# Decoder layer with bidirectional state-space scan, attention and top-1 expert routing

A Trainium2 kernel in raw Bass, and a series of changes to it. Each change is traced through the code, then its result is given.

The kernel runs one decoder layer as five hand-ordered instruction streams (sync, gpsimd, scalar, tensor, vector) over eight batches of 128 tokens. A Python list, `plan`, gives most PSUM results a bank, and for these per-bank `full` and `read` counters order the fill by the tensor engine, the copy-out and the next fill. After the scan and attention, tokens are routed in the two batch groups of `ROUTES`: gate logits come from the transposed residuals in `rawT`, while `x2` holds the normalized rows that gpsimd scatters into `d_slots` by indirect DMA. The slots are loaded into `xe` under the semaphores `xe_in`, each expert runs two products around a Relu, and a last norm is applied per tile. Rows normalized without an expert are stored first, and the expert rows are scattered over them afterwards.

## The inputs

The reference program's inputs, by name, type and shape:

~~~text
x: float32 [8, 128, 128]
ctx_1024: float32 [8, 128, 128]
L0_attn_in_proj_w: float32 [512, 128]
L0_attn_conv_w: float32 [256, 1, 4]
L0_attn_conv_bias: float32 [256]
L0_attn_x_proj_w: float32 [40, 256]
L0_attn_dt_proj_w: float32 [256, 8]
L0_attn_dt_proj_bias: float32 [256]
L0_attn_A_log: float32 [256, 16]
L0_attn_D_skip: float32 [256]
L0_attn_convb_w: float32 [256, 1, 4]
L0_attn_convb_bias: float32 [256]
L0_attn_x_proj_b_w: float32 [40, 256]
L0_attn_dt_proj_b_w: float32 [256, 8]
L0_attn_dt_proj_b_bias: float32 [256]
L0_attn_A_b_log: float32 [256, 16]
L0_attn_D_b_skip: float32 [256]
L0_attn_out_proj_w: float32 [128, 256]
L0_xattn_Wq: float32 [128, 128]
L0_xattn_Wk: float32 [128, 128]
L0_xattn_Wv: float32 [128, 128]
L0_xattn_Wo: float32 [128, 128]
L0_ffn_gate_w: float32 [128, 8]
L0_ffn_w1: float32 [8, 128, 512]
L0_ffn_w2: float32 [8, 512, 128]
~~~

## The kernel

This version passes the check below. Parts that the changes do not touch are left out, as marked.

~~~python
from contextlib import ExitStack
import concourse.bass as bass
from concourse import mybir
F32 = mybir.dt.float32
BF16 = mybir.dt.bfloat16
U32 = mybir.dt.uint32
ALU = mybir.AluOpType
ACT = mybir.ActivationFunctionType
AX = mybir.AxisListType
P = 128
BANK = 512
EPS = 1e-5
def decoder_layer_kernel(nc, x, ctx_1024, in_proj_w, conv_w, conv_bias, x_proj_w, dt_proj_w, dt_proj_bias,
                         A_log, D_skip, convb_w, convb_bias, x_proj_b_w, dt_proj_b_w, dt_proj_b_bias,
                         A_b_log, D_b_skip, out_proj_w, Wq, Wk, Wv, Wo, gate_w, w1, w2, out):
    B, S, D = x.shape
    T = B * S
    TH = T // 2
    HB = B // 2
    DI = in_proj_w.shape[0] // 2
    NH = DI // P
    N = A_log.shape[1]
    R = dt_proj_w.shape[1]
    K = conv_w.shape[2]
    PAD = K - 1
    SP = S + 2 * PAD
    QUAD = 32
    B0, C0 = QUAD - N, 2 * QUAD - N
    XM = 3 * QUAD + R + 1
    VB = 2
    PAIRS = (B - VB) // 2
    RING = 4
    STEPS = 2 * N
    DA_BANKS, HT_BANK, Y_BANK = 3, 3, 5
    HEADS = 16
    DH = D // HEADS
    GH = 4
    CH = 8
    PARTS = {"A": (0, 2), "B": (2, 4), "C": (4, 8)}
    ROUTES = ((0, B // 2 + 1), (B // 2 + 1, B))
    E = gate_w.shape[1]
    F = w1.shape[2]
    FC = F // P
    CAP = 160
    EXTRA = CAP - P
    PER_B = P // EXTRA
    SLOTS = E * CAP
    ST = SLOTS // P
    ROW = D + 2
    SCALE = float(DH) ** -0.5
    assert S == P and D == P and TH == BANK and NH == 2 and CH * S == 2 * BANK
    d_slots = nc.dram_tensor("dispatched_tokens", (SLOTS, ROW), F32).ap()
    out_rows = out.rearrange("b s d -> (b s) d")
    d_b = nc.dram_tensor("b_rows", (2, N, T), F32).ap()
    with ExitStack() as ctx:
        def sb(name, shape, dt=F32):
            return ctx.enter_context(nc.sbuf_tensor(name, shape, dt))
        def sem(name):
            return ctx.enter_context(nc.semaphore(name))
        bank = ctx.enter_context(nc.psum_tensor("bank", [P, 8, BANK], F32))
# ... lines 61 to 158 left out
        def col(vec, h):
            return vec_cols[:, NH * vec + h:NH * vec + h + 1]
# ... lines 161 to 182 left out
        slots_ok, zero_ok = sem("slots_ok"), sem("zero_ok")
        dispatched = [sem("first_batches_dispatched")] + [sem(f"batch{b}_dispatched") for b in range(B // 2, B)]
        LOADS = ((E, ST), (0, 1), (1, 2), (2, 4), (4, E))
        xe_in = [sem(f"xe_in{k}") for k in range(len(LOADS))]
        alone_ok, alone_out, stored = sem("alone_ok"), sem("alone_out"), sem("stored")
        token_ok, tile_var_ok = sem("token_ok"), sem("tile_var_ok")
        tile_std_ok, tile_ok = sem("tile_std_ok"), sem("tile_ok")
        centre_ok, std_ok = sem("centre_ok"), sem("std_ok")
        DONE = [j for e in range(E) for j in ((e, E + e // PER_B) if e % PER_B == PER_B - 1 else (e,))]
        plan = [("xT0", 0), ("xT1", 1), ("winT", 2), ("wkT0", 3), ("xi0", 5), ("xi1", 6), ("xproj", 7), ("dtw", 2)]
        plan += [("u0_0", 0), ("wkT1", 4), ("u0_1", 1), ("x0_0", 5), ("x0_1", 6), ("qkv", 3), ("woutT", 4)]
        plan += [(f"d0{h}{th}", 2 * h + th) for h in range(NH) for th in range(2)]
        plan += [("u1_0", 4), ("u1_1", 5), ("z00", 6), ("z01", 7), ("z10", 0), ("z11", 1)]
        plan += [("x1_0", 2), ("x1_1", 3), ("c0", 0), ("d100", 5), ("d101", 6), ("d110", 7), ("d111", 4), ("c1", 1), ("skip", 3)]
        plan += [("ctxT0", 5), ("ctxT1", 6), ("k0", 5), ("k1", 6)]
        scan_from = len(plan)
        plan += [(f"y{p}", Y_BANK + p) for p in range(PAIRS)]
        plan += [("yTA", 0), ("oA", 1), ("yTB", 2), ("oB", 1), ("x1TA", 0), ("v0", 5), ("qA", 2), ("centred", 6)]
        plan += [("s0", 0, 2), ("s1", 2, 2), ("yTC0", 7), ("yTC1", 6)]
        BETWEEN = {1: [("x1TB", 6), ("oC", 7), ("qB", 6)], 3: [("v1", 7)], 4: [("x1TC", 7)], 5: [("qC", 7)]}
        for i in range(2 * B):
            if 1 <= i < 2 * B - 1:
                plan += [(f"s{i + 1}", 2 * ((i + 1) % 2), 2)]
            plan += BETWEEN.get(i, [])
            if i % 2 == 1 and i >= 5:
                plan += [(f"avq{i // 2 - 2}", 7)]
            if i % 2 == 0 and i >= 6:
                plan += [(f"oT{i // 2 - 3}", 7)]
            if i >= 1:
                plan += [(f"pT{i - 1}", 4, 2)]
            if i % 2 == 0 and i >= 2:
                plan += [(f"av{i // 2 - 1}", 6)]
            if i % 2 == 0 and i >= 6:
                plan += [(f"wo{i // 2 - 3}", 7)]
        plan += [("raw0", 0), ("logits0", 1), (f"oT{B - 3}", 7), (f"pT{2 * B - 1}", 4, 2), (f"av{B - 1}", 6), ("count0", 2), ("raw4", 3)]
        plan += [(f"avq{B - 2}", 3), (f"avq{B - 1}", 0), (f"wo{B - 3}", 7), (f"oT{B - 2}", 1), (f"oT{B - 1}", 2)]
        plan += [(f"wo{B - 2}", 3), (f"wo{B - 1}", 4), ("raw1", 5), ("raw2", 6), ("logits1", 1), ("count1", 2)]
        plan += [("xeX", 5), ("xeT0", 0), ("xeT1", 7)]
        for e in range(E + 2):
            plan += [(f"h{e}", 1 + 2 * (e % 2), 2)] if e < E else []
            plan += [(f"xeT{e + 2}", 0)] if e < E - 2 else []
            plan += [(f"eoT{e - 1}", 5)] if 1 <= e <= E else []
            plan += [(f"eo{DONE[n]}", 6 + n % 2) for n in range(len(DONE)) if DONE[n] == e - 2 or DONE[n] >= E and DONE[n - 1] == e - 2]
        where, before, holder, uses = {}, {}, [None] * 8, [0] * 8
        for n, (name, i, *width) in enumerate(plan):
            if n == scan_from:
                held_at_scan, holder = list(holder), [None] * Y_BANK + holder[Y_BANK:]
# ... lines 230 to 233 left out
            for k in banks:
                holder[k] = name
        def wait_read(eng, name):
            i, n = where[name]
            eng.wait_ge(read[i], n + 1)
        def to_fill(pe, name):
            for old in before[name]:
                wait_read(pe, old)
            return bank[:, where[name][0], :]
        def filled(name, last):
            last.then_inc(full[where[name][0]], 1)
        def to_read(eng, name):
            i, n = where[name]
            eng.wait_ge(full[i], n + 1)
            return bank[:, i, :]
        def was_read(name, last):
            last.then_inc(read[where[name][0]], 1)
        TILES = [(h, q) for q in range(2) for h in range(NH)]
        def half(th):
            return slice(TH * th, TH * th + TH)
        def group(g):
            return slice(HB * g, HB * g + HB)
        def tiles(ap, n):
            return ap.rearrange("p (a c) -> p a c", a=n)
        def hT(g, b):
            return bank[:, HT_BANK + (b // 2) % 2, DI * (b % 2):DI * (b % 2) + DI]
        def scans_of(g, h):
            return 4 * g + 2 + h + 1
        def pairs_of(g, b):
            return HB * g + b // 2 + 1
        def sums_of(g, b):
            return VB * g + b + 1
        def parts_of(g, b):
            return (B - VB) * g + b - VB + 1
        def adds_of(g, p):
            return PAIRS * g + p + 1
        def load_tiles(eng, k):
            tile = slice(*LOADS[k])
            d_xe = d_slots.rearrange("(j p) d -> p j d", p=P)
            eng.dma_start(xe[:, tile, :], d_xe[:, tile, :]).then_inc(xe_in[k], 16)
        block = ctx.enter_context(nc.Block())
        @block.sync
        def _(sp):
            sp.dma_start(x_tok[:, :, :], x.rearrange("b s d -> s b d")).then_inc(x_in, 16)
            sp.dma_start(win, in_proj_w.rearrange("(c p) d -> p c d", p=P)).then_inc(win_in, 16)
            for dr in range(2):
                sp.dma_start(cw[:, dr, :, :],
                             mamba_in[dr][0].rearrange("(h p) a k -> p h (a k)", p=P)).then_inc(conv_w_in, 16)
            for dr in range(2):
                _, cb, xp, _, _, _, dsk = mamba_in[dr]
                for v, vec in ((dr, cb), (2 + dr, dsk)):
                    sp.dma_start(vec_rows[NH * v:NH * v + NH, :],
                                 vec.rearrange("(h p) -> h p", p=P)).then_inc(small_in, 16)
                sp.dma_start(xproj[:, dr, :], xp).then_inc(small_in, 16)
            sp.dma_start(wout, out_proj_w).then_inc(wout_in, 16)
            for n, w in enumerate((Wq, Wk, Wv, Wo)):
                sp.dma_start(wqkvo[:, n, :], w).then_inc(attn_w_in, 16)
            sp.dma_start(ctx_tok[:, :, :], ctx_1024.rearrange("b s d -> s b d")).then_inc(ctx_in, 16)
            sp.dma_start(gate[:, :], gate_w).then_inc(moe_w_in, 16)
            sp.dma_start(w1_sb[:, :, :], w1.rearrange("e d f -> d e f")).then_inc(moe_w_in, 16)
            sp.dma_start(w2_sb[:, :, :, :], w2.rearrange("e (c p) d -> p e c d", p=P)).then_inc(moe_w_in, 16)
            sp.wait_ge(consts_ok, 1)
            sp.dma_start(d_slots.rearrange("(j p) d -> p j d", p=P),
                         zeros[:, :].unsqueeze(1).to_broadcast([P, ST, ROW])).then_inc(zero_ok, 16)
            for g in range(STEPS):
                dr, n = g // N, g % N
                if g in (0, RING):
                    now = g // RING
                    for th in range(2):
                        wait_read(sp, f"x{now}_{th}")
                    sp.dma_start(d_b[now], rows[B0:B0 + N, now, :]).then_inc(b_rows_out, 16)
                if n == 0:
                    sp.wait_ge(b_rows_out, 16 * (dr + 1))
                if g >= RING:
                    sp.wait_ge(dBx_ok, NH * (g - RING) + NH)
                sp.dma_start(b_bc[:, g % RING, :], d_b[dr, n:n + 1, :].to_broadcast([P, T])).then_inc(b_in[g % RING], 16)
            sp.wait_ge(dispatched[0], 16 * HB)
            for k in range(1, HB + 1):
                sp.wait_ge(dispatched[k], 16)
            for k in (1, 3, 4):
                load_tiles(sp, k)
            sp.wait_ge(alone_ok, B)
            sp.dma_start(out.rearrange("b s d -> s b d"), y_alone).then_inc(alone_out, 16)
            sp.wait_ge(alone_out, 16)
            sp.wait_ge(stored, 16 * ST)
        @block.gpsimd
        def _(gp):
            steps = [0]
            def link(ins):
                steps[0] += 1
                ins.then_inc(pool, 1)
                gp.wait_ge(pool, steps[0])
# ... lines 326 to 360 left out
            def add_log_1(h):
                for th in range(2):
                    wait_read(gp, f"d1{h}{th}")
                gp.wait_ge(log_ok, NH + h + 1)
                gp.tensor_tensor(delta[:, 1, h, :], delta[:, 1, h, :], soft[1][h][1], ALU.add).then_inc(delta_ok, 1)
            def weigh_u1(h):
                gp.wait_ge(delta_ok, NH + h + 1)
                gp.tensor_tensor(du[:, 1, h, :], delta[:, 1, h, :], uT[:, 1, h, :], ALU.mult).then_inc(du_ok, 1)
# ... lines 369 to 385 left out
            def rstd_of(norm, g, first, last):
                gp.wait_ge(var_ok, B * norm + last)
                link(gp.tensor_scalar(rstd[:, first:last], moments[:, first:last, 1], EPS, None, ALU.add))
                gp.tensor_tensor(rstd[:, first:last], rstd[:, first:last], neg_half[:, first:last],
                                 ALU.pow).then_inc(rstd_ok, 1)
            gp.wait_ge(dA_ok, 4 * STEPS)
            gp.memset(v_pad[:, :, :, DH + 1:32], 0.0).then_inc(v_zero, 1)
            gp.memset(v_pad[:, :, :, DH:DH + 1], 1.0).then_inc(v_zero, 1)
            for g, name in enumerate("ABC"):
                rstd_of(0, g, *PARTS[name])
            gp.iota(x2[:, :, D + 1:ROW], pattern=[[-S, B], [0, 1]], base=T, channel_multiplier=-1,
                    allow_small_or_imprecise_dtypes=True).then_inc(token_ok, 1)
            rstd_of(1, 0, *ROUTES[0])
            gp.wait_ge(zero_ok, 16)
            gp.wait_ge(token_ok, 1)
            for g, (first, last) in enumerate(ROUTES):
                gp.wait_ge(slots_ok, 2 * (g + 1))
                for b in range(first, last):
                    if b == 3:
                        rstd_of(1, 1, *ROUTES[1])
                    gp.wait_ge(x2_ok, b + 1)
                    gp.indirect_dma_start(d_slots, bass.IndirectOffsetOnAxis(slot_u[:, b:b + 1], 0), x2[:, b, :], None,
                                          bounds_check=SLOTS - 1, oob_is_err=False).then_inc(dispatched[max(b - HB + 1, 0)], 16)
            for k in range(len(LOADS)):
                gp.wait_ge(xe_in[k], 16)
            gp.tensor_scalar(token_u[:, :], xe[:, :, D + 1], -1.0, float(T), ALU.mult, ALU.add).then_inc(token_ok, 1)
            gp.wait_ge(token_ok, 2)
            gp.wait_ge(alone_out, 16)
            for n, j in enumerate(DONE):
                gp.wait_ge(tile_ok, n + 1)
                gp.indirect_dma_start(out_rows, bass.IndirectOffsetOnAxis(token_u[:, j:j + 1], 0), y_tile[:, j, :],
                                      None, bounds_check=T - 1, oob_is_err=False).then_inc(stored, 16)
        @block.scalar
        def _(sc):
            def evacuate(name, dst, rearranged=lambda ap: ap, func=ACT.Copy, **how):
                was_read(name, sc.activation(dst, rearranged(to_read(sc, name)), func, **how))
            evacuate("xT1", xT[:, group(1), PAD:PAD + S], lambda ap: tiles(ap, HB))
            evacuate("winT", winT[:, :, :], lambda ap: tiles(ap, 2 * NH))
            evacuate("wkT0", wkT[:, 0, :, :], lambda ap: tiles(ap, K))
            for th in range(2):
                evacuate(f"xi{th}", xi[:, group(th), PAD:PAD + S], lambda ap: tiles(ap, HB))
            sc.wait_ge(small_gp_in, 16 * 6)
            sc.activation(a_neg[:, :, :, :], a_log[:, :, :, :], ACT.Exp).then_inc(a_exp, 1)
            sc.preload_act_table(ACT.Silu)
            evacuate("dtw", dtT[0:XM, :, :, :].rearrange("p a h e -> p (a h) e"),
                     lambda ap: tiles(ap, 2 * NH)[0:XM, :, :])
            evacuate("wkT1", wkT[:, 1, :, :], lambda ap: tiles(ap, K))
            def silu_first(dr, th):
                evacuate(f"u{dr}_{th}", uT[:, dr, 0, half(th)], func=ACT.Silu, bias=col(dr, 0))
            def silu_second(dr, th):
                sc.wait_ge(conv_ok, 2 * dr + th + 1)
                sc.activation(uT[:, dr, 1, half(th)], u_pre[:, dr, half(th)], ACT.Silu,
                              bias=col(dr, 1)).then_inc(silu_ok, 1)
            def copy_rows(dr, th):
                src = to_read(sc, f"x{dr}_{th}")
                sc.wait_ge(one_rows_ok, 1)
                last = sc.activation(rows[0:XM, dr, half(th)], src[0:XM, :], ACT.Identity, bias=one_rows[0:XM, :])
                was_read(f"x{dr}_{th}", last)
            def exp_abs(dr, h):
                e, _ = soft[dr][h]
                for th in range(2):
                    sc.activation(e[:, half(th)], to_read(sc, f"d{dr}{h}{th}"), ACT.Abs).then_inc(abs_ok, 1)
                sc.wait_ge(abs_ok, 2 * NH * dr + 2 * h + 2)
                sc.activation(e, e, ACT.Exp, scale=-1.0).then_inc(exp_abs_ok, 1)
            def log_one_plus(dr, h):
                e, _ = soft[dr][h]
                sc.wait_ge(exp_abs_ok, NH * dr + h + 1)
                sc.activation(delta[:, dr, h, :], e, ACT.Ln, bias=1.0).then_inc(log_ok, 1)
            def silu_z(q):
                h, th = q // 2, q % 2
                evacuate(f"z{h}{th}", szT[:, h, half(th)], func=ACT.Silu)
# ... lines 457 to 533 left out
            def mask_keys(g, j):
                sc.activation(k_maskT[:, group(g), j, :], tiles(kT[:, half(g)], HB), ACT.Copy,
                              scale=head_mask[:, j:j + 1]).then_inc(masks_ok, 1)
            def copy_v(g):
                evacuate(f"v{g}", v_pad[:, group(g), :, 0:DH].rearrange("p b h e -> p (b h) e"),
                         lambda ap: tiles(ap, HB * HEADS))
            def copy_part(kind, name, dst):
                first, last = PARTS[name]
                evacuate(f"{kind}{name}", dst[:, S * first:S * last], lambda ap: ap[:, 0:S * (last - first)])
# ... lines 543 to 556 left out
            def route_exp(g):
                bs = slice(*ROUTES[g])
                sc.wait_ge(gate_d, g + 1)
                sc.activation(route[:, 1, bs, :], route[:, 0, bs, :], ACT.Exp).then_inc(gate_exp, 1)
            def copy_probs(c):
                to_read(sc, f"pT{c}")
                if c >= 2:
                    if c % 2:
                        to_read(sc, f"av{c // 2 - 1}")
                    else:
                        sc.wait_ge(av_half, c // 2)
                was_read(f"pT{c}", sc.activation(probT[c % 2].rearrange("p h k -> p (h k)"),
                                                 bank[:, 4:6, :].rearrange("p a t -> p (a t)"), ACT.Copy))
            def copy_values(b):
                if b >= 2:
                    to_read(sc, f"avq{b - 2}")
                evacuate(f"av{b}", avT[b % 2])
            def copy_out(b):
                if b >= 2:
                    to_read(sc, f"wo{b - 2}")
                evacuate(f"oT{b}", oT[b % 2], lambda ap: ap[:, 0:S])
            for i in range(2 * B):
                if i == 5:
# ... lines 580 to 595 left out
                if i == 3:
                    copy_v(1)
                if i % 2 == 1 and i >= 5:
                    copy_out(i // 2 - 2)
            copy_probs(2 * B - 1)
            route_exp(0)
            copy_values(B - 1)
            copy_out(B - 2)
            copy_out(B - 1)
            evacuate("raw1", rawT[:, S * (HB + 1):S * (B - 1)], lambda ap: ap[:, 0:S * (HB - 2)])
            evacuate("raw2", rawT[:, S * (B - 1):T], lambda ap: ap[:, 0:S])
            route_exp(1)
            sc.preload_act_table(ACT.Sqrt)
            sc.wait_ge(centre_ok, 1)
            sc.wait_ge(var_ok, 3 * B)
            sc.activation(std[:, :], moments[:, :, 1], ACT.Sqrt, bias=eps[:, :]).then_inc(std_ok, 1)
            def root_of_tile(n):
                j = DONE[n]
                sc.wait_ge(tile_var_ok, n + 1)
                sc.activation(tile_std[:, j:j + 1], tile_moments[:, j, 1:2], ACT.Sqrt, bias=eps[:, :]).then_inc(tile_std_ok, 1)
            def copy_xe(e):
                evacuate(f"xeT{e}", xeT[:, e, 0:P], lambda ap: ap[:, 0:P])
            for k in range(HB + 1):
                sc.wait_ge(dispatched[k], 16 if k else 16 * HB)
            for k in (0, 2):
                load_tiles(sc, k)
            copy_xe(0)
            copy_xe(1)
            for e in range(E):
                to_read(sc, f"h{e}")
                if e >= 2:
                    to_read(sc, f"eoT{e - 2}")
                i = where[f"h{e}"][0]
                was_read(f"h{e}", sc.activation(
                    hid[e % 2], bank[:, i:i + 2, :].rearrange("p a (c s) -> p (a c) s", c=2)[:, :, 0:CAP], ACT.Relu))
                if e < E - 2:
                    copy_xe(e + 2)
                for n in range(len(DONE)):
                    if DONE[n] < E and DONE[n] == e - 2 or DONE[n] >= E and DONE[n - 1] == e - 2:
                        root_of_tile(n)
            src = to_read(sc, f"eoT{E - 1}")
            sc.activation(eoT[:, E - 1, :], src[:, 0:P], ACT.Copy)
            at = EXTRA * (PER_B - 1)
            was_read(f"eoT{E - 1}", sc.activation(extraT[:, (E - 1) // PER_B, at:at + EXTRA], src[:, P:CAP], ACT.Copy))
            for n in range(len(DONE)):
                if DONE[n] in (E - 2, E - 1, ST - 1):
                    root_of_tile(n)
        @block.tensor
        def _(pe):
            def turn(dst, src):
                return pe.transpose(dst, src, ident[0:src.shape[0], 0:src.shape[0]])
            def turn_group(name, sources):
                dst = to_fill(pe, name)
                for n, src in enumerate(sources):
                    last = turn(dst[0:src.shape[1], src.shape[0] * n:src.shape[0] * (n + 1)], src)
                filled(name, last)
            def keep_busy(k, times):
                for _ in range(times):
                    turn(bank[:, k, 0:P], ident[:, :])
# ... lines 655 to 661 left out
            def turn_taps(dr):
                pe.wait_ge(wk_ok, K * (dr + 1))
                turn_group(f"wkT{dr}", [wk[:, dr, k, :] for k in range(K)])
# ... lines 665 to 667 left out
            def project_in(name, c, th):
                dst = to_fill(pe, name)
                filled(name, pe.matmul(dst, winT[:, c, :], xT[:, group(th), PAD:PAD + S], start=True, stop=True))
# ... lines 671 to 683 left out
            RX = R + 2 * N
# ... lines 685 to 700 left out
            def turn_c(dr):
                dst = to_fill(pe, f"c{dr}")
                for b in range(B):
                    last = pe.transpose(dst[:, QUAD * b:QUAD * b + QUAD], rows[QUAD:2 * QUAD, dr, S * b:S * b + S],
                                        ident[QUAD:2 * QUAD, QUAD:2 * QUAD])
                filled(f"c{dr}", last)
            def project_delta(dr, j):
                h, th = j // 2, j % 2
                dst = to_fill(pe, f"d{dr}{h}{th}")
                filled(f"d{dr}{h}{th}", pe.matmul(dst, dtT[QUAD * j:QUAD * j + R + 1, dr, h, :],
                                                  rows[QUAD * j:QUAD * j + R + 1, dr, half(th)], start=True, stop=True))
# ... lines 712 to 796 left out
            def y_rows(b, h):
                if b < VB:
                    return acc[:, b, P * h:P * h + P]
                return y_sb[:, (b - VB) // 2, DI * (b % 2) + P * h:DI * (b % 2) + P * h + P]
# ... lines 801 to 810 left out
            def turn_x1(name):
                first, last_b = PARTS[name]
                pe.wait_ge(x1_ok, last_b)
                turn_group(f"x1T{name}", [x1[:, b, :] for b in range(first, last_b)])
# ... lines 815 to 820 left out
            def values(g, batches):
                dst = to_fill(pe, f"v{g}") if batches[0] == 0 else bank[:, where[f"v{g}"][0], :]
                for b in batches:
                    t0 = TH * g + S * b
                    last = pe.matmul(dst[:, D * b:D * b + D], ctxT[:, t0:t0 + S], qkvoT[:, 2, :],
                                     start=True, stop=True)
                if batches[-1] == HB - 1:
                    filled(f"v{g}", last)
# ... lines 829 to 861 left out
            def turn_probs(i):
                pe.wait_ge(exp_ok, i + 1)
                to_fill(pe, f"pT{i}")
                for h in range(CH):
                    last = turn(bank[:, 4 + h // 4, S * (h % 4):S * (h % 4) + S], prob[i % 3][:, h, :])
                filled(f"pT{i}", last)
            def weigh_values(i):
                b, c = i // 2, i % 2
                wait_read(pe, f"v{b // HB}")
                wait_read(pe, f"pT{i}")
                dst = bank[:, where[f"av{b}"][0], :] if c else to_fill(pe, f"av{b}")
                for h in range(CH * c, CH * c + CH):
                    g, j = h // GH, h % GH
                    last = pe.matmul(dst[32 * j:32 * j + 32, S * g:S * g + S], v_pad[:, b, h, :],
                                     probT[c][:, h % CH, :], start=True, stop=True)
                if not c:
                    last.then_inc(av_half, 1)
                else:
                    filled(f"av{b}", last)
            def turn_values(b):
                wait_read(pe, f"av{b}")
                dst = to_fill(pe, f"avq{b}")
                for g in range(HEADS // GH):
                    last = turn(dst[:, S * g:S * g + S], avT[b % 2][:, S * g:S * g + S])
                filled(f"avq{b}", last)
            def turn_out(b):
                wait_read(pe, f"avq{b}")
                dst = to_fill(pe, f"oT{b}")
                filled(f"oT{b}", turn(dst[:, 0:S], o_tok[b % 2]))
            def project_out(b):
                wait_read(pe, f"oT{b}")
                dst = to_fill(pe, f"wo{b}")
                filled(f"wo{b}", pe.matmul(dst[:, 0:D], oT[b % 2], qkvoT[:, 3, :], start=True, stop=True))
            def turn_residuals(name, first, last_b):
                dst = to_fill(pe, name)
                for b in range(first, last_b):
                    wait_read(pe, f"wo{b}")
                    last = turn(dst[:, S * (b - first):S * (b - first) + S], res2[:, b, :])
                filled(name, last)
            def gate_logits(g):
                first, last_b = ROUTES[g]
                dst = to_fill(pe, f"logits{g}")
                wait_read(pe, "centred")
                wait_read(pe, f"raw{g}")
                for b in range(first, last_b):
                    if b in (HB, B - 1):
                        wait_read(pe, "raw4" if b == HB else "raw2")
                    last = pe.matmul(dst[:, E * (b - first):E * (b - first) + E], rawT[:, S * b:S * b + S], gate_c[:, :],
                                     start=True, stop=True)
                filled(f"logits{g}", last)
            def count_tokens(g):
                first, last_b = ROUTES[g]
                many = last_b - first
                pe.wait_ge(consts_ok, 5)
                pe.wait_ge(route_mask, g + 1)
                dst = to_fill(pe, f"count{g}")
                masks = route_mask_bf[:, :, :].rearrange("p b e -> p (b e)")
                pe.matmul(dst[:, 0:many * E], tri[:, :], masks[:, E * first:E * last_b], start=True, stop=False,
                          skip_group_check=True)
                for ago in range(1, last_b):
                    skipped = max(ago - first, 0)
                    last = pe.matmul(dst[:, E * skipped:E * many], ones[:, :],
                                     masks[:, E * (first + skipped - ago):E * (last_b - ago)],
                                     start=False, stop=(ago == last_b - 1), skip_group_check=True)
                filled(f"count{g}", last)
# ... lines 927 to 934 left out
            for i in range(2 * B):
# ... lines 936 to 941 left out
                if i >= 1:
                    turn_probs(i - 1)
                if i == 1:
                    turn_x1("B")
                    project_y("C")
                    queries("B")
                if i == 4:
                    turn_x1("C")
                if i == 2 * B - 1:
                    turn_residuals("raw0", 0, HB)
                if i % 2 == 1 and i >= 5:
                    turn_values(i // 2 - 2)
                if i >= 2:
                    weigh_values(i - 2)
                if i == 3:
                    values(1, range(HB))
                if i % 2 == 0 and i >= 6:
                    project_out(i // 2 - 3)
            turn_residuals("raw4", HB, HB + 1)
            gate_logits(0)
            turn_out(B - 3)
            turn_probs(2 * B - 1)
            weigh_values(2 * B - 2)
            count_tokens(0)
            weigh_values(2 * B - 1)
            turn_values(B - 2)
            turn_values(B - 1)
            project_out(B - 3)
            turn_out(B - 2)
            turn_out(B - 1)
            project_out(B - 2)
            project_out(B - 1)
            turn_residuals("raw1", HB + 1, B - 1)
            turn_residuals("raw2", B - 1, B)
            gate_logits(1)
            count_tokens(1)
            wait_read(pe, f"wo{B - 3}")
            idle_bank = where[f"wo{B - 3}"][0]
            keep_busy(idle_bank, 16)
            pe.wait_ge(slots_ok, 4)
            keep_busy(idle_bank, 16)
            for k in range(1, HB + 1):
                pe.wait_ge(dispatched[k], 16)
                keep_busy(idle_bank, 11)
            keep_busy(idle_bank, 5)
            def turn_xe(e):
                pe.wait_ge(xe_in[[k for k, (first, last) in enumerate(LOADS) if first <= e < last][0]], 16)
                dst = to_fill(pe, f"xeT{e}")
                filled(f"xeT{e}", turn(dst[:, 0:P], xe[:, e, 0:D]))
            pe.wait_ge(xe_in[0], 16)
            dst = to_fill(pe, "xeX")
            for k in range(ST - E):
                last = turn(dst[:, P * k:P * k + P], xe[:, E + k, 0:D])
            filled("xeX", last)
            turn_xe(0)
            turn_xe(1)
            wait_read(pe, "xeX")
            def first_product(e):
                wait_read(pe, f"xeT{e}")
                to_fill(pe, f"h{e}")
                for c in range(FC):
                    at = (BANK // 2) * (c % 2)
                    last = pe.matmul(bank[:, where[f"h{e}"][0] + c // 2, at:at + CAP],
                                     w1_sb[:, e, P * c:P * c + P], xeT[:, e, :], start=True, stop=True)
                filled(f"h{e}", last)
            def second_product(e, chunks):
                wait_read(pe, f"h{e}")
                dst = bank[:, where[f"eoT{e}"][0], :] if chunks[0] else to_fill(pe, f"eoT{e}")
                for c in chunks:
                    last = pe.matmul(dst[:, 0:CAP], w2_sb[:, e, c, :], hid[e % 2][:, c, :],
                                     start=(c == 0), stop=(c == FC - 1))
                if chunks[-1] == FC - 1:
                    filled(f"eoT{e}", last)
            def turn_back(e):
                wait_read(pe, f"eoT{e}")
                dst = to_fill(pe, f"eo{e}")
                filled(f"eo{e}", turn(dst[:, 0:D], eoT[:, e, :]))
# ... lines 1019 to 1035 left out
        def _(ve):
            steps = [0]
            def link(ins):
                steps[0] += 1
                ins.then_inc(dve, 1)
                ve.wait_ge(dve, steps[0])
            def evacuate(name, dst, rearranged=lambda ap: ap):
                was_read(name, ve.tensor_copy(dst, rearranged(to_read(ve, name))))
            evacuate("xT0", xT[:, group(0), PAD:PAD + S], lambda ap: tiles(ap, HB))
# ... lines 1045 to 1084 left out
            def clear_edge(k, dr):
                edge = (S - 1) * dr
                ve.memset(tiles(bank[:, k, :], HB)[:, :, edge:edge + 1], 0.0).then_inc(edge_ok, 1)
# ... lines 1088 to 1104 left out
            def weigh_u(h):
                ve.wait_ge(delta_ok, h + 1)
                ve.wait_ge(silu_ok, 2)
                ve.tensor_tensor(du[:, 0, h, :], delta[:, 0, h, :], uT[:, 0, h, :], ALU.mult).then_inc(du_ok, 1)
# ... lines 1109 to 1163 left out
            def moments_of(res, b):
                link(ve.bn_stats(stats[:, b, :], res[:, b, 0:D]))
                ve.bn_aggr(moments[:, b, :], stats[:, b, :]).then_inc(var_ok, 1)
            def normalize(res, dst, norm, g, first, last, done):
                if norm < 2:
                    ve.wait_ge(rstd_ok, 3 * norm + g + 1)
                for b in range(first, last):
                    ve.tensor_scalar(dst[:, b, 0:D], res[:, b, 0:D], moments[:, b, 0:1], rstd[:, b:b + 1],
                                     ALU.subtract, ALU.mult).then_inc(done, 1)
# ... lines 1173 to 1187 left out
            def add_residual(b):
                src = to_read(ve, f"wo{b}")
                was_read(f"wo{b}", ve.tensor_tensor(res2[:, b, :], src[:, 0:D], x1[:, b, :], ALU.add))
# ... lines 1191 to 1206 left out
            def normalize_values(b):
                by_head = to_read(ve, f"avq{b}").rearrange("p (h e) -> p h e", h=HEADS)
                if b:
                    wait_read(ve, f"avq{b - 1}")
                link(ve.reciprocal(inv_sum[:, :], by_head[:, :, DH]))
                if b >= 2:
                    to_read(ve, f"oT{b - 2}")
                was_read(f"avq{b}", ve.tensor_tensor(o_tok[b % 2].rearrange("p (h e) -> p h e", h=HEADS),
                                                     by_head[:, :, 0:DH],
                                                     inv_sum[:, :].unsqueeze(2).to_broadcast([P, HEADS, DH]), ALU.mult))
            def over_e(ap, many):
                return ap.unsqueeze(2).to_broadcast([P, many, E])
            def choose_expert(g):
                bs = slice(*ROUTES[g])
                many = bs.stop - bs.start
                top, chosen = (route_b[:, k, bs] for k in (0, 1))
                shifted, scratch = route[:, 0, bs, :], route[:, 2, bs, :]
                logits = tiles(to_read(ve, f"logits{g}")[:, 0:many * E], many)
                link(ve.tensor_reduce(top, logits, AX.X, ALU.max))
                steps[0] += 1
                ve.tensor_tensor(scratch, logits, over_e(top, many), ALU.is_ge).then_inc(dve, 1)
                at_top = steps[0]
                was_read(f"logits{g}", ve.tensor_tensor(shifted, logits, over_e(top, many), ALU.subtract))
                ve.wait_ge(dve, at_top)
                link(ve.tensor_tensor(scratch, scratch, rev_e[:, bs, :], ALU.mult))
                link(ve.tensor_reduce(chosen, scratch, AX.X, ALU.max))
                ve.tensor_tensor(route_mask_bf[:, bs, :], rev_e[:, bs, :], over_e(chosen, many),
                                 ALU.is_equal).then_inc(route_mask, 1)
                wait_read(ve, f"logits{g}")
                ve.wait_ge(rstd_ok, 3 + g + 1)
                ve.tensor_tensor(shifted, shifted, over_e(rstd[:, bs], many), ALU.mult).then_inc(gate_d, 1)
            def place_tokens(g):
                bs = slice(*ROUTES[g])
                many = bs.stop - bs.start
                chosen, total, shift, place, over, slot = (route_b[:, k, bs] for k in range(1, 7))
                e_exp, scratch = route[:, 1, bs, :], route[:, 2, bs, :]
                link(ve.tensor_scalar(shift, chosen, float(EXTRA - P), float(P - EXTRA * E), ALU.mult, ALU.add))
                counts = tiles(to_read(ve, f"count{g}")[:, 0:many * E], many)
                ve.wait_ge(route_mask, g + 1)
                was_read(f"count{g}", ve.tensor_tensor(scratch, counts, route_mask_bf[:, bs, :], ALU.mult))
                wait_read(ve, f"count{g}")
                link(ve.tensor_reduce(place, scratch, AX.X, ALU.add))
                ve.scalar_tensor_tensor(slot, chosen, -float(EXTRA), place, ALU.mult, ALU.add)
                ve.tensor_scalar(over, place, float(CAP), float(4 * SLOTS), ALU.is_gt, ALU.mult)
                link(ve.scalar_tensor_tensor(shift, place, float(P), shift, ALU.is_le, ALU.mult))
                ve.wait_ge(gate_exp, g + 1)
                link(ve.tensor_reduce(total, e_exp, AX.X, ALU.add))
                link(ve.scalar_tensor_tensor(slot, slot, float(SLOTS - P - 1), shift, ALU.add, ALU.add))
                ve.tensor_tensor(slot_u[:, bs], slot, over, ALU.add).then_inc(slots_ok, 1)
                ve.reciprocal(x2[:, bs, D], total).then_inc(slots_ok, 1)
            def end_batch(b):
                wait_read(ve, f"wo{b}")
                moments_of(res2, b)
            for i in range(2 * B):
                shift_scores(i)
                if i == 0:
                    normalize(res1, x1, 0, 1, *PARTS["B"], x1_ok)
                    for h in range(NH):
                        was_read(f"yTC{h}", gate_y("C", h, f"yTC{h}"))
                if i == 2:
                    add_x("C")
                if i == 3:
                    normalize(res1, x1, 0, 2, *PARTS["C"], x1_ok)
                if i == 2 * B - 1:
                    evacuate("raw0", rawT[:, half(0)])
                if i % 2 == 1 and i >= 5:
                    normalize_values(i // 2 - 2)
                if i % 2 == 0 and i >= 8:
                    end_batch(i // 2 - 4)
            evacuate("raw4", rawT[:, S * HB:S * HB + S], lambda ap: ap[:, 0:S])
            end_batch(B - 4)
            choose_expert(0)
            normalize(res2, x2, 1, 0, 0, 2, x2_ok)
            place_tokens(0)
            normalize_values(B - 2)
            normalize_values(B - 1)
            add_residual(B - 3)
            normalize(res2, x2, 1, 0, 2, 3, x2_ok)
            end_batch(B - 3)
            add_residual(B - 2)
            normalize(res2, x2, 1, 0, 3, 4, x2_ok)
            add_residual(B - 1)
            normalize(res2, x2, 1, 0, 4, 5, x2_ok)
            end_batch(B - 2)
            end_batch(B - 1)
            choose_expert(1)
            normalize(res2, x2, 1, 1, B - 3, B - 2, x2_ok)
            place_tokens(1)
            normalize(res2, x2, 1, 1, B - 2, B, x2_ok)
            for b in range(B):
                moments_of(x2, b)
            ve.wait_ge(std_ok, 1)
            link(ve.reciprocal(rstd[:, :], std[:, :]))
            normalize(x2, y_alone, 2, 0, 0, B, alone_ok)
            def finish_tile(j):
                src = to_read(ve, f"eo{j}")
                for k in range(len(LOADS)):
                    ve.wait_ge(xe_in[k], 16)
                was_read(f"eo{j}", ve.scalar_tensor_tensor(res3[:, j, :], src[:, 0:D], xe[:, j, D:D + 1], xe[:, j, 0:D],
                                                           ALU.mult, ALU.add))
                wait_read(ve, f"eo{j}")
                link(ve.bn_stats(tile_stats[:, j, :], res3[:, j, :]))
                ve.bn_aggr(tile_moments[:, j, :], tile_stats[:, j, :]).then_inc(tile_var_ok, 1)
            def store_tile(j):
                ve.wait_ge(tile_std_ok, DONE.index(j) + 1)
                link(ve.reciprocal(tile_rstd[:, j:j + 1], tile_std[:, j:j + 1]))
                ve.tensor_scalar(y_tile[:, j, :], res3[:, j, :], tile_moments[:, j, 0:1], tile_rstd[:, j:j + 1],
                                 ALU.subtract, ALU.mult).then_inc(tile_ok, 1)
            evacuate("xeX", xeT[:, :, P:CAP], lambda ap: ap[:, 0:P * (ST - E)].rearrange("p (e s) -> p e s", e=E))
            for e in range(E):
                if e < E - 1:
                    src = to_read(ve, f"eoT{e}")
                    ve.tensor_copy(eoT[:, e, :], src[:, 0:P])
                    at = EXTRA * (e % PER_B)
                    was_read(f"eoT{e}", ve.tensor_copy(extraT[:, e // PER_B, at:at + EXTRA], src[:, P:CAP]))
                if e >= 2:
                    store_tile(e - 2)
                    if (e - 1) % PER_B == 0:
                        store_tile(E + (e - 2) // PER_B)
                if e >= 1:
                    finish_tile(e - 1)
                    if e % PER_B == 0:
                        finish_tile(E + (e - 1) // PER_B)
            finish_tile(E - 1)
            store_tile(E - 2)
# ... lines 1332 to 1334 left out
_INS = ["x", "ctx_1024", "L0_attn_in_proj_w", "L0_attn_conv_w", "L0_attn_conv_bias", "L0_attn_x_proj_w",
# ... lines 1336 to 1339 left out
def kernel(**inputs):
# ... lines 1341 to 1346 left out
    for name in _INS:
        a = _np.ascontiguousarray(inputs[name])
        arrays[f"in_{name}"] = a
        args.append(nc.dram_tensor(f"in_{name}", a.shape, _mybir.dt.from_np(a.dtype), kind="ExternalInput").ap())
    shape = inputs["x"].shape
    args.append(nc.dram_tensor("out_0", shape, _mybir.dt.from_np(_np.dtype("float32")), kind="ExternalOutput").ap())
# ... lines 1353 to 1356 left out
~~~

## The check

Each version is built for the chip and then run in the instruction-level simulator with its race detector on. The run must end, and the outputs must be finite and agree with the reference within bounds. A version can fail by a data race (a PSUM bank conflict among them), a semaphore race, a deadlock, NaN or inf, wrong values, a read of memory that it has not written, or a refusal by the build. The simulator fills memory that was never written with NaN and refuses most reads of bytes that still belong to an earlier tile.

## Change 1, to the kernel above

~~~diff
--- before.py
+++ after.py
@@ -267,10 +267,6 @@
             return (B - VB) * g + b - VB + 1
         def adds_of(g, p):
             return PAIRS * g + p + 1
-        def load_tiles(eng, k):
-            tile = slice(*LOADS[k])
-            d_xe = d_slots.rearrange("(j p) d -> p j d", p=P)
-            eng.dma_start(xe[:, tile, :], d_xe[:, tile, :]).then_inc(xe_in[k], 16)
         block = ctx.enter_context(nc.Block())
         @block.sync
         def _(sp):
@@ -310,8 +306,9 @@
             sp.wait_ge(dispatched[0], 16 * HB)
             for k in range(1, HB + 1):
                 sp.wait_ge(dispatched[k], 16)
-            for k in (1, 3, 4):
-                load_tiles(sp, k)
+            d_xe = d_slots.rearrange("(j p) d -> p j d", p=P)
+            for k, (first, last) in enumerate(LOADS):
+                sp.dma_start(xe[:, first:last, :], d_xe[:, first:last, :]).then_inc(xe_in[k], 16)
             sp.wait_ge(alone_ok, B)
             sp.dma_start(out.rearrange("b s d -> s b d"), y_alone).then_inc(alone_out, 16)
             sp.wait_ge(alone_out, 16)
@@ -401,7 +398,7 @@
             for g, (first, last) in enumerate(ROUTES):
                 gp.wait_ge(slots_ok, 2 * (g + 1))
                 for b in range(first, last):
-                    if b == 3:
+                    if b == 2:
                         rstd_of(1, 1, *ROUTES[1])
                     gp.wait_ge(x2_ok, b + 1)
                     gp.indirect_dma_start(d_slots, bass.IndirectOffsetOnAxis(slot_u[:, b:b + 1], 0), x2[:, b, :], None,
@@ -615,10 +612,6 @@
                 sc.activation(tile_std[:, j:j + 1], tile_moments[:, j, 1:2], ACT.Sqrt, bias=eps[:, :]).then_inc(tile_std_ok, 1)
             def copy_xe(e):
                 evacuate(f"xeT{e}", xeT[:, e, 0:P], lambda ap: ap[:, 0:P])
-            for k in range(HB + 1):
-                sc.wait_ge(dispatched[k], 16 if k else 16 * HB)
-            for k in (0, 2):
-                load_tiles(sc, k)
             copy_xe(0)
             copy_xe(1)
             for e in range(E):
@@ -633,10 +626,6 @@
                 for n in range(len(DONE)):
                     if DONE[n] < E and DONE[n] == e - 2 or DONE[n] >= E and DONE[n - 1] == e - 2:
                         root_of_tile(n)
-            src = to_read(sc, f"eoT{E - 1}")
-            sc.activation(eoT[:, E - 1, :], src[:, 0:P], ACT.Copy)
-            at = EXTRA * (PER_B - 1)
-            was_read(f"eoT{E - 1}", sc.activation(extraT[:, (E - 1) // PER_B, at:at + EXTRA], src[:, P:CAP], ACT.Copy))
             for n in range(len(DONE)):
                 if DONE[n] in (E - 2, E - 1, ST - 1):
                     root_of_tile(n)
@@ -1314,11 +1303,10 @@
                                  ALU.subtract, ALU.mult).then_inc(tile_ok, 1)
             evacuate("xeX", xeT[:, :, P:CAP], lambda ap: ap[:, 0:P * (ST - E)].rearrange("p (e s) -> p e s", e=E))
             for e in range(E):
-                if e < E - 1:
-                    src = to_read(ve, f"eoT{e}")
-                    ve.tensor_copy(eoT[:, e, :], src[:, 0:P])
-                    at = EXTRA * (e % PER_B)
-                    was_read(f"eoT{e}", ve.tensor_copy(extraT[:, e // PER_B, at:at + EXTRA], src[:, P:CAP]))
+                src = to_read(ve, f"eoT{e}")
+                ve.tensor_copy(eoT[:, e, :], src[:, 0:P])
+                at = EXTRA * (e % PER_B)
+                was_read(f"eoT{e}", ve.tensor_copy(extraT[:, e // PER_B, at:at + EXTRA], src[:, P:CAP]))
                 if e >= 2:
                     store_tile(e - 2)
                     if (e - 1) % PER_B == 0:
~~~

The change issues all five `xe` loads from the sync queue, moves `rstd_of(1, 1, ...)` one dispatch earlier, and has the vector engine rather than the scalar engine copy out `eoT{E - 1}`. Two things are to be checked: whether `var_ok` reaches `2 * B` without needing the dispatch of batch 2, and whether each `eoT` bank is read by exactly one engine and signalled once.

`rstd_of(1, 1, *ROUTES[1])` waits for `var_ok` 16. Gpsimd has already waited for 8 in the call for `PARTS["C"]`, and each `end_batch` adds one: batches 0 to 3 in the vector loop, then `end_batch(B - 4)` to `end_batch(B - 1)`. Up to that last call the vector queue waits for PE banks, for `gate_exp` 1 and for `rstd_ok` 4, which `rstd_of(1, 0, *ROUTES[0])` gives ahead of the dispatch loop. PE first waits on `dispatched` after `count_tokens(1)`. The vector wait for `rstd_ok` 5 stands in `choose_expert(1)`, after `end_batch(B - 1)`. The count reaches 16 with batch 2 still undispatched.

`second_product` fills `eoT{e}` in bank 5 once per expert. The scalar block for `eoT{E - 1}` is gone and `if e < E - 1` no longer guards the vector copies. Each trip copies columns `0:P` and `P:CAP` and passes only the second copy to `was_read`. One engine reads each fill, and `read` rises once per fill.

Each entry of `LOADS` is now issued once, on sync, so each `xe_in[k]` receives exactly the 16 its readers wait for.

Verdict: it passes the check.

Result: the version passed the check.

## Change 2, to the kernel above

~~~diff
--- before.py
+++ after.py
@@ -310,8 +310,9 @@
             sp.wait_ge(dispatched[0], 16 * HB)
             for k in range(1, HB + 1):
                 sp.wait_ge(dispatched[k], 16)
-            for k in (1, 3, 4):
-                load_tiles(sp, k)
+            d_xe = d_slots.rearrange("(j p) d -> p j d", p=P)
+            for k, (first, last) in enumerate(LOADS):
+                sp.dma_start(xe[:, first:last, :], d_xe[:, first:last, :]).then_inc(xe_in[k], 16)
             sp.wait_ge(alone_ok, B)
             sp.dma_start(out.rearrange("b s d -> s b d"), y_alone).then_inc(alone_out, 16)
             sp.wait_ge(alone_out, 16)
@@ -401,7 +402,7 @@
             for g, (first, last) in enumerate(ROUTES):
                 gp.wait_ge(slots_ok, 2 * (g + 1))
                 for b in range(first, last):
-                    if b == 3:
+                    if b == 2:
                         rstd_of(1, 1, *ROUTES[1])
                     gp.wait_ge(x2_ok, b + 1)
                     gp.indirect_dma_start(d_slots, bass.IndirectOffsetOnAxis(slot_u[:, b:b + 1], 0), x2[:, b, :], None,
~~~

The change makes the sync queue issue a load for every entry of `LOADS` and moves `rstd_of(1, 1, ...)` one dispatch earlier on gpsimd. Two things are to be checked: whether a wait for 16 on each `xe_in[k]` covers every DMA that writes that slice of `xe`, and whether `var_ok` reaches `2 * B` without needing the dispatch of batch 2.

`LOADS` has five entries, and the new sync loop issues one DMA for each, adding 16 to every `xe_in[k]`. The scalar queue still runs `for k in (0, 2):` with `load_tiles(sc, k)`. So `xe[:, E:ST, :]` and `xe[:, 1:2, :]` each have two writers, and `xe_in[0]` and `xe_in[2]` end at 32.

Both queues wait for the `dispatched` semaphores just before issuing. Neither waits for `xe_in[0]`, so nothing orders the scalar queue's write of `xe[:, E:ST, :]` against the sync queue's. Entry 0 comes first in both loops, so this pair is met before the pair of entry 2. The bytes are equal, but the count is spoiled: the Trainium skill's page "DMA: Bandwidth & Descriptors" says that DMAs sharing a semaphore fill each other's count. `pe.wait_ge(xe_in[0], 16)` can pass on eight engines of each transfer while other partitions have not landed.

The other place holds: `end_batch(B - 1)` raises `var_ok` to 16 after vector waits on PE banks, `gate_exp` 1 and `rstd_ok` 4, none of which needs batch 2 dispatched. The two writes to `xe` race.

Verdict: it fails with a data race.

Result: the version failed with a data race.

~~~text
RaceCondition: Single-core race (core 0)
WRITE(arena) without proper synchronization with prior op WRITE(arena) that updates xe_in0 to 16, but this WRITE only waited on xe_in0 >= 0. Both are SDMA packets (numbered per (queue, engine) ring, over the whole run, in the order their producers registered them): prior is packets on HWDGE queue of SP (qSPDynamicHW) engines 0,1,2,3,4,5,6,7,8,9,10,11,12,13,14,15 (#54 on engine 0); current is packets on HWDGE queue of Activation (qActDynamicHW) engines 0,1,2,3,4,5,6,7,8,9,10,11,12,13,14,15 (#0 on engine 0): different DMA queues, and nothing but a waited semaphore orders packets across queues. R [cut]
[cut]
~~~

## Change 3, to the kernel above

~~~diff
--- before.py
+++ after.py
@@ -37,7 +37,7 @@
     GH = 4
     CH = 8
     PARTS = {"A": (0, 2), "B": (2, 4), "C": (4, 8)}
-    ROUTES = ((0, B // 2 + 1), (B // 2 + 1, B))
+    ROUTES = ((0, B // 2), (B // 2, B))
     E = gate_w.shape[1]
     F = w1.shape[2]
     FC = F // P
~~~

The change redraws `ROUTES` so that batch 4 belongs to the second routing group instead of the first. Two things are to be checked: whether `rstd[:, 4:5]` holds the second norm's value when `normalize(res2, x2, 1, 0, 4, 5, x2_ok)` reads it, and whether `gate_logits(1)` waits for `raw4` before it reads batch 4 of `rawT`.

With `B` = 8 the groups are batches 0 to 3 and 4 to 7. The named `normalize` waits for `rstd_ok` 4, given once columns 0:4 are written. Column 4 now belongs to the call that waits for `var_ok` 16, and `end_batch(B - 2)` and `end_batch(B - 1)` follow this `normalize` on the vector queue, which is strict FIFO (the Trainium skill, "PSUM — Partial Sum Buffer"). It therefore reads the first norm's value, with no write racing it.

That value is positive, so each row of batch 4 in `x2` is the right row times a positive factor. The expert path is two products around `ACT.Relu`, and `res3` adds its weighted result to `xe`; all scale by that factor, and the last norm divides it out, as it does for `y_alone`. Within that norm only `EPS`, 1e-5 beside the variance, does not scale. The gate reads `rawT`, and `choose_expert(1)` multiplies by column 4 after `rstd_ok` 5.

`gate_logits(1)` covers batches 4 to 7. At `b == HB` it runs `wait_read` on `raw4`, signalled by the vector copy into `rawT[:, S * HB:S * HB + S]`. `raw1` brings 5 and 6, `raw2` brings 7.

Verdict: it passes the check.

Result: the version passed the check.

## Change 4, on top of change 1

~~~diff
--- before.py
+++ after.py
@@ -398,7 +398,7 @@
             for g, (first, last) in enumerate(ROUTES):
                 gp.wait_ge(slots_ok, 2 * (g + 1))
                 for b in range(first, last):
-                    if b == 2:
+                    if b == 3:
                         rstd_of(1, 1, *ROUTES[1])
                     gp.wait_ge(x2_ok, b + 1)
                     gp.indirect_dma_start(d_slots, bass.IndirectOffsetOnAxis(slot_u[:, b:b + 1], 0), x2[:, b, :], None,
~~~

The change moves gpsimd's `rstd_of(1, 1, *ROUTES[1])` from before the dispatch of batch 2 to before that of batch 3. Two things are to be checked: whether the vector engine raises `x2_ok` to 3 before it waits in `choose_expert(1)` for `rstd_ok` 5, and whether the columns of `rstd` written there are apart from those the first route's `normalize` calls still read.

Before batch 2 is dispatched gpsimd waits for `slots_ok` 2 and `x2_ok` 3. `place_tokens(0)` raises `slots_ok` twice. The calls `normalize(res2, x2, 1, 0, 0, 2, x2_ok)` and `normalize(res2, x2, 1, 0, 2, 3, x2_ok)` raise `x2_ok` to 3, and they wait only for `rstd_ok` 4, which `rstd_of(1, 0, *ROUTES[0])` gives ahead of the dispatch loop. Both stand before `end_batch(B - 3)`, and so before `choose_expert(1)`. Gpsimd therefore issues batch 2 and reaches the moved call. Its wait for `var_ok` 16 is met by `end_batch(B - 1)`, also ahead of `choose_expert(1)`, so `rstd_ok` 5 arrives.

The moved call writes `rstd[:, 5:8]`. The first route's `normalize` calls read `rstd[:, b:b + 1]` for `b` from 0 to 4, and `choose_expert(0)` reads columns 0:5. The first norm's reads of columns 5 to 7, for `PARTS["C"]`, stand at `i == 3` on the vector queue, ahead of every `end_batch`. The next readers of those columns, `choose_expert(1)` and the second route's `normalize`, wait for `rstd_ok` 5. The columns are apart.

Verdict: it passes the check.

Result: the version passed the check.

## Change 5, to the kernel above

~~~diff
--- before.py
+++ after.py
@@ -1290,9 +1290,8 @@
             end_batch(B - 2)
             end_batch(B - 1)
             choose_expert(1)
-            normalize(res2, x2, 1, 1, B - 3, B - 2, x2_ok)
             place_tokens(1)
-            normalize(res2, x2, 1, 1, B - 2, B, x2_ok)
+            normalize(res2, x2, 1, 1, *ROUTES[1], x2_ok)
             for b in range(B):
                 moments_of(x2, b)
             ve.wait_ge(std_ok, 1)
@@ -1314,11 +1313,10 @@
                                  ALU.subtract, ALU.mult).then_inc(tile_ok, 1)
             evacuate("xeX", xeT[:, :, P:CAP], lambda ap: ap[:, 0:P * (ST - E)].rearrange("p (e s) -> p e s", e=E))
             for e in range(E):
-                if e < E - 1:
-                    src = to_read(ve, f"eoT{e}")
-                    ve.tensor_copy(eoT[:, e, :], src[:, 0:P])
-                    at = EXTRA * (e % PER_B)
-                    was_read(f"eoT{e}", ve.tensor_copy(extraT[:, e // PER_B, at:at + EXTRA], src[:, P:CAP]))
+                src = to_read(ve, f"eoT{e}")
+                ve.tensor_copy(eoT[:, e, :], src[:, 0:P])
+                at = EXTRA * (e % PER_B)
+                was_read(f"eoT{e}", ve.tensor_copy(extraT[:, e // PER_B, at:at + EXTRA], src[:, P:CAP]))
                 if e >= 2:
                     store_tile(e - 2)
                     if (e - 1) % PER_B == 0:
~~~

The change normalizes the whole second route in one call after `place_tokens(1)` and lets the vector loop copy out `eoT{e}` for every expert. Two things are to be checked: whether `x2_ok` still rises in the batch order that the gpsimd dispatch waits for, and whether `eoT{E - 1}` is copied out and passed to `was_read` by one engine only.

The first route's calls raise `x2_ok` to 5. The joined call loops over batches 5, 6 and 7 and raises it to 6, 7 and 8. Gpsimd dispatches batch `b` after `x2_ok` `b + 1`, and batch 5 needs `slots_ok` 4 from `place_tokens(1)` in any case. The order holds.

`second_product` fills `eoT{E - 1}` in bank 5. The vector loop, now without `if e < E - 1`, reads columns `0:P` and `P:CAP` of it. The scalar queue still has its block after the expert loop, which runs `to_read(sc, f"eoT{E - 1}")` and copies the same columns. Each copies after a wait for the `full` count of bank 5, and neither waits for the other. Scalar's last wait on the vector engine before that block is `tile_var_ok` for tile `E - 3`, raised in trip `E - 2`, before these vector copies. Two engines may thus read bank 5 at once on all partitions, which the Trainium skill's page "PSUM — Partial Sum Buffer" names a collision, reads included.

A second fault follows: both engines write `eoT[:, E - 1, :]`, and `read` rises twice for one fill. Each instruction reads its bank before it writes, so the bank conflict is met first.

Verdict: it fails with a data race.

Result: the version failed with a data race.

~~~text
PsumBankConflict: PSUM bank conflict (core 0): Activation READ(bank) and the earlier DVE READ(bank) both use PSUM bank 5, partitions 0-31, and nothing orders them: the earlier instruction is DVE instruction #483 and engine Activation is only synchronized with DVE instructions through #481. Two engines may not access one 2048-byte PSUM bank within the same 32-partition quadrant at the same time, reads included and whether or not their bytes overlap (here partitions 0-127 on DVE and 0-127 on Activation): the bank is one single-ported RAM per partition and the hardware does not arbitrate. On trn2 the NEFF runs to completion and NRT reports TRAINIUM_NC_ERROR_TYPE_PSUM_COLLISION (NRT_EXEC_COMPLETED_WITH_ERR, code 1004), a colliding read can return corrupted data and a colliding Activation or DVE write is mostly dropped; measured for every pairing of a PE write, an Activation read or write and a DVE read or write in one block, clean across quadrants and across banks. Order the two with a semaphore wait, or put them on different banks. (neuron-cc's scheduler fences such pairs, in a pass concourse does not run; Tile serializes the accesses to each PSUM bank.)
[cut]
~~~

## Change 6, on top of change 1

~~~diff
--- before.py
+++ after.py
@@ -37,7 +37,7 @@
     GH = 4
     CH = 8
     PARTS = {"A": (0, 2), "B": (2, 4), "C": (4, 8)}
-    ROUTES = ((0, B // 2 + 1), (B // 2 + 1, B))
+    ROUTES = ((0, B // 2), (B // 2, B))
     E = gate_w.shape[1]
     F = w1.shape[2]
     FC = F // P
@@ -214,7 +214,7 @@
                 plan += [(f"av{i // 2 - 1}", 6)]
             if i % 2 == 0 and i >= 6:
                 plan += [(f"wo{i // 2 - 3}", 7)]
-        plan += [("raw0", 0), ("logits0", 1), (f"oT{B - 3}", 7), (f"pT{2 * B - 1}", 4, 2), (f"av{B - 1}", 6), ("count0", 2), ("raw4", 3)]
+        plan += [("raw0", 0), ("logits0", 1), (f"oT{B - 3}", 7), (f"pT{2 * B - 1}", 4, 2), (f"av{B - 1}", 6), ("count0", 2)]
         plan += [(f"avq{B - 2}", 3), (f"avq{B - 1}", 0), (f"wo{B - 3}", 7), (f"oT{B - 2}", 1), (f"oT{B - 1}", 2)]
         plan += [(f"wo{B - 2}", 3), (f"wo{B - 1}", 4), ("raw1", 5), ("raw2", 6), ("logits1", 1), ("count1", 2)]
         plan += [("xeX", 5), ("xeT0", 0), ("xeT1", 7)]
@@ -599,7 +599,7 @@
             copy_values(B - 1)
             copy_out(B - 2)
             copy_out(B - 1)
-            evacuate("raw1", rawT[:, S * (HB + 1):S * (B - 1)], lambda ap: ap[:, 0:S * (HB - 2)])
+            evacuate("raw1", rawT[:, S * HB:S * (B - 1)], lambda ap: ap[:, 0:S * (HB - 1)])
             evacuate("raw2", rawT[:, S * (B - 1):T], lambda ap: ap[:, 0:S])
             route_exp(1)
             sc.preload_act_table(ACT.Sqrt)
@@ -893,8 +893,8 @@
                 wait_read(pe, "centred")
                 wait_read(pe, f"raw{g}")
                 for b in range(first, last_b):
-                    if b in (HB, B - 1):
-                        wait_read(pe, "raw4" if b == HB else "raw2")
+                    if b == B - 1:
+                        wait_read(pe, "raw2")
                     last = pe.matmul(dst[:, E * (b - first):E * (b - first) + E], rawT[:, S * b:S * b + S], gate_c[:, :],
                                      start=True, stop=True)
                 filled(f"logits{g}", last)
@@ -937,7 +937,7 @@
                 if i == 4:
                     turn_x1("C")
                 if i == 2 * B - 1:
-                    turn_residuals("raw0", 0, HB)
+                    turn_residuals("raw0", *ROUTES[0])
                 if i % 2 == 1 and i >= 5:
                     turn_values(i // 2 - 2)
                 if i >= 2:
@@ -946,7 +946,6 @@
                     values(1, range(HB))
                 if i % 2 == 0 and i >= 6:
                     project_out(i // 2 - 3)
-            turn_residuals("raw4", HB, HB + 1)
             gate_logits(0)
             turn_out(B - 3)
             turn_probs(2 * B - 1)
@@ -960,7 +959,7 @@
             turn_out(B - 1)
             project_out(B - 2)
             project_out(B - 1)
-            turn_residuals("raw1", HB + 1, B - 1)
+            turn_residuals("raw1", HB, B - 1)
             turn_residuals("raw2", B - 1, B)
             gate_logits(1)
             count_tokens(1)
@@ -1262,26 +1261,21 @@
                     normalize_values(i // 2 - 2)
                 if i % 2 == 0 and i >= 8:
                     end_batch(i // 2 - 4)
-            evacuate("raw4", rawT[:, S * HB:S * HB + S], lambda ap: ap[:, 0:S])
             end_batch(B - 4)
+            normalize(res2, x2, 1, 0, *ROUTES[0], x2_ok)
             choose_expert(0)
-            normalize(res2, x2, 1, 0, 0, 2, x2_ok)
             place_tokens(0)
             normalize_values(B - 2)
             normalize_values(B - 1)
             add_residual(B - 3)
-            normalize(res2, x2, 1, 0, 2, 3, x2_ok)
             end_batch(B - 3)
             add_residual(B - 2)
-            normalize(res2, x2, 1, 0, 3, 4, x2_ok)
             add_residual(B - 1)
-            normalize(res2, x2, 1, 0, 4, 5, x2_ok)
             end_batch(B - 2)
             end_batch(B - 1)
             choose_expert(1)
-            normalize(res2, x2, 1, 1, B - 3, B - 2, x2_ok)
             place_tokens(1)
-            normalize(res2, x2, 1, 1, B - 2, B, x2_ok)
+            normalize(res2, x2, 1, 1, *ROUTES[1], x2_ok)
             for b in range(B):
                 moments_of(x2, b)
             ve.wait_ge(std_ok, 1)
~~~

The change splits routing into two groups of four batches, folds `raw4` into `raw1`, and gathers the `normalize` calls into one per route. Two things are to be checked: whether `rstd_of(1, 0, ...)` has all the `var_ok` it needs before the vector engine waits in the moved `normalize`, and whether batch `HB` of `rawT` is filled through `raw1` before `gate_logits(1)` reads it.

`rstd_of(1, 0, *ROUTES[0])` now covers columns 0:4 and waits for `var_ok` 12: eight from the first norm and four from `end_batch` of batches 0 to 3. Those four run at `i` = 8, 10, 12 and 14 of the vector loop, and `end_batch(B - 4)` even makes it 13. All stand before the moved `normalize(res2, x2, 1, 0, *ROUTES[0], x2_ok)`, whose wait for `rstd_ok` 4 can thus be met. It raises `x2_ok` to 4, and the second call, after `rstd_ok` 5, continues from 5 to 8 in batch order.

`turn_residuals("raw1", HB, B - 1)` puts batches 4, 5 and 6 into columns 0:384 of bank 5, inside its 512. Scalar copies `ap[:, 0:S * (HB - 1)]`, the same 384 columns, to `rawT[:, S * HB:S * (B - 1)]`, so each batch lands under its own index. `gate_logits(1)` runs `wait_read(pe, f"raw{g}")` with `g` = 1 before its first product and waits for `raw2` at batch 7. Batch `HB` is complete when it is read. The `raw4` plan entry, transpose, copy and wait all go together, so no count is left waiting for it.

Verdict: it passes the check.

Result: the version passed the check.

## Change 7, on top of change 4

~~~diff
--- before.py
+++ after.py
@@ -960,7 +960,7 @@
             turn_out(B - 1)
             project_out(B - 2)
             project_out(B - 1)
-            turn_residuals("raw1", HB + 1, B - 1)
+            turn_residuals("raw1", HB, B - 1)
             turn_residuals("raw2", B - 1, B)
             gate_logits(1)
             count_tokens(1)
~~~

The change starts the tensor engine's `raw1` transposes at batch `HB` instead of `HB + 1`, so three batches are turned into that bank. Two things are to be checked: whether the added `wait_read` on the `wo` of batch `HB` can be met at that point, and whether the columns of `raw1` that the scalar engine copies hold the batches its `rawT` slice names.

`turn_residuals` runs `wait_read(pe, f"wo{b}")` for each batch, so the diff adds a wait on `wo4`. Earlier on the same queue `turn_residuals("raw4", HB, HB + 1)` has already waited for that read. The `read` counters only rise, so the added wait passes at once and nothing stalls.

The destination is `dst[:, S * (b - first):S * (b - first) + S]`, and `first` is now 4. Bank 5 holds batch 4 in columns 0:128, batch 5 in 128:256 and batch 6 in 256:384. Scalar still runs `evacuate("raw1", rawT[:, S * (HB + 1):S * (B - 1)], lambda ap: ap[:, 0:S * (HB - 2)])`, which copies columns 0:256 to the places of batches 5 and 6. So `rawT` has batch 4 under index 5 and batch 5 under index 6, while the real batch 6 is never copied.

`gate_logits(1)` multiplies those columns, so tokens of batches 5 and 6 get logits of other tokens. `choose_expert(1)` picks experts from them, and the reciprocal of `total` weights the result, while `x2` still holds their own rows. The outputs of those batches are finite and wrong.

Verdict: it gives wrong values.

Result: the version gave wrong values.

~~~text
output 0 (8, 128, 128): relative error 1.692e-01 (under 2e-2 is asked for); farthest at (6, 87, 112): -1.167696475982666 for 0.9736971259117126
~~~
